# Reordered per-step schedule of the pipelined second block on four engines, with the rotary helper on GpSimd split in two

A Trainium2 kernel in raw Bass, reviewed for correctness before it was run.

## The reference

~~~python
import numpy as np
import jax
import jax.numpy as jnp
def _softmax(x, axis=-1):
    return jax.nn.softmax(x, axis=axis)
def _gelu(x):
    return jax.nn.gelu(x, approximate=True)
def _silu(x):
    return jax.nn.silu(x)
def _sigmoid(x):
    return jax.nn.sigmoid(x)
def _layernorm(x, axis=-1, eps=1e-05):
    m = jnp.mean(x, axis=axis, keepdims=True)
    v = jnp.var(x, axis=axis, keepdims=True)
    return (x - m) / jnp.sqrt(v + eps)
def _scatter_add(tgt, idx, src, axis=0):
    return tgt.at[idx].add(src)
def _segment_sum(src, seg, n):
    return jax.ops.segment_sum(src, seg, n)
kernel_name = 'mk_seq_preln_d1_jaxref_r8_9670b2'
def setup_inputs(seed: int=0):
    np.random.seed(seed)
    _w = jnp.asarray
    def _L0_attn_setup():
        import jax, jax.numpy as jnp
        import numpy as np
        from math import sqrt
        EMBED_DIM = 128
        NUM_HEADS = 16
        HEAD_DIM = EMBED_DIM // NUM_HEADS
        CAUSAL = True
        key = jax.random.key(seed)
        ks = jax.random.split(key, 5)
        B, S, E = (2, 256, EMBED_DIM)
        x = jax.random.normal(ks[0], (B, S, E), dtype=jnp.float32)
        scale = 1.0 / sqrt(E)
        Wq = jax.random.normal(ks[1], (E, E), dtype=jnp.float32) * scale
        Wk = jax.random.normal(ks[2], (E, E), dtype=jnp.float32) * scale
        Wv = jax.random.normal(ks[3], (E, E), dtype=jnp.float32) * scale
        Wo = jax.random.normal(ks[4], (E, E), dtype=jnp.float32) * scale
        return {'x': x, 'Wq': Wq, 'Wk': Wk, 'Wv': Wv, 'Wo': Wo}
    _L0_attn_in = _L0_attn_setup()
    def _L0_ffn_setup():
        import jax, jax.numpy as jnp
        import numpy as np
        DIM = 128
        DEPTH = 6
        HEADS = 16
        DIM_HEAD = 64
        WINDOW = 32
        INNER = HEADS * DIM_HEAD
        DIM_INNER = int(DIM * 4 * 2 / 3)
        QK_SCALE = 8.0
        def shift_tokens(t):
            a, s = jnp.split(t, 2, -1)
            s = jnp.pad(s, ((0, 0), (1, 0), (0, 0)))[:, :-1]
            return jnp.concatenate([a, s], -1)
        def l2norm(t):
            return t / jnp.maximum(jnp.linalg.norm(t, axis=-1, keepdims=True), 1e-12)
        def rotate_half(x):
            x1, x2 = jnp.split(x, 2, -1)
            return jnp.concatenate([-x2, x1], -1)
        def rotary_tables(n):
            half = jnp.arange(0, DIM_HEAD, 2, dtype=jnp.float32)
            inv_freq = 1.0 / 10000.0 ** (half / DIM_HEAD)
            t = jnp.arange(n, dtype=jnp.float32)
            freqs = t[:, None] * inv_freq[None, :]
            freqs = jnp.concatenate([freqs, freqs], -1)
            base_scale = (half + 0.4 * DIM_HEAD) / (1.4 * DIM_HEAD)
            power = (t - n // 2) / (WINDOW // 2)
            scale = base_scale[None, :] ** power[:, None]
            scale = jnp.concatenate([scale, scale], -1)
            return (freqs, scale)
        def local_attention(q, k, v):
            b, h, n, d = q.shape
            w = WINDOW
            nw = n // w
            bq = q.reshape(b, h, nw, w, d)
            bk = k.reshape(b, h, nw, w, d)
            bv = v.reshape(b, h, nw, w, d)
            def look(t):
                p = jnp.pad(t, ((0, 0), (0, 0), (1, 0), (0, 0), (0, 0)))
                return jnp.concatenate([p[:, :, :nw], p[:, :, 1:]], axis=3)
            bk2, bv2 = (look(bk), look(bv))
            seq = jnp.arange(n).reshape(nw, w)
            seq_p = jnp.pad(seq, ((1, 0), (0, 0)), constant_values=-1)
            jt = jnp.concatenate([seq_p[:nw], seq_p[1:]], axis=1)
            it = seq[:, :, None]
            jb = jt[:, None, :]
            mask = (it < jb) | (it > jb + w) | (jb == -1)
            sim = jnp.einsum('bhwie,bhwje->bhwij', bq, bk2) * QK_SCALE
            sim = jnp.where(mask, -jnp.finfo(sim.dtype).max, sim)
            attn = jax.nn.softmax(sim, -1)
            out = jnp.einsum('bhwij,bhwje->bhwie', attn, bv2)
            return out.reshape(b, h, n, d)
        def attn_layer(x, Wqkv, qs, ksc, Wo):
            b, n, _ = x.shape
            qkv = x @ Wqkv
            q, k, v = jnp.split(qkv, 3, -1)
            sh = lambda t: t.reshape(b, n, HEADS, DIM_HEAD).transpose(0, 2, 1, 3)
            q, k, v = (sh(q), sh(k), sh(v))
            q = l2norm(q) * qs
            k = l2norm(k) * ksc
            freqs, scale = rotary_tables(n)
            cos, sin = (jnp.cos(freqs), jnp.sin(freqs))
            q = q * cos * scale + rotate_half(q) * sin * scale
            inv = 1.0 / scale
            k = k * cos * inv + rotate_half(k) * sin * inv
            out = local_attention(q, k, v)
            out = out.transpose(0, 2, 1, 3).reshape(b, n, INNER)
            return out @ Wo
        def ffn_layer(x, g, bln, W1, b1, W2, b2):
            mu = x.mean(-1, keepdims=True)
            var = ((x - mu) ** 2).mean(-1, keepdims=True)
            xn = (x - mu) / jnp.sqrt(var + 1e-05) * g + bln
            hg = xn @ W1 + b1
            a, gate = jnp.split(hg, 2, -1)
            return a * jax.nn.gelu(gate, approximate=False) @ W2 + b2
        key = jax.random.key(seed)
        ks = jax.random.split(key, 8)
        B, N = (2, 256)
        init = lambda k, shape: jax.random.normal(k, shape, jnp.float32) * 0.02
        return {'x': jax.random.normal(ks[0], (B, N, DIM), jnp.float32), 'Wqkv': init(ks[1], (DEPTH, DIM, 3 * INNER)), 'q_scale': jnp.ones((DEPTH, DIM_HEAD), jnp.float32), 'k_scale': jnp.ones((DEPTH, DIM_HEAD), jnp.float32), 'Wo': init(ks[2], (DEPTH, INNER, DIM)), 'ln_g': jnp.ones((DEPTH, DIM), jnp.float32), 'ln_b': jnp.zeros((DEPTH, DIM), jnp.float32), 'W1': init(ks[3], (DEPTH, DIM, 2 * DIM_INNER)), 'b1': jnp.zeros((DEPTH, 2 * DIM_INNER), jnp.float32), 'W2': init(ks[4], (DEPTH, DIM_INNER, DIM)), 'b2': jnp.zeros((DEPTH, DIM), jnp.float32)}
    _L0_ffn_in = _L0_ffn_setup()
    _d = {'L0_attn_x': _L0_attn_in['x'], 'L0_attn_Wq': _L0_attn_in['Wq'], 'L0_attn_Wk': _L0_attn_in['Wk'], 'L0_attn_Wv': _L0_attn_in['Wv'], 'L0_attn_Wo': _L0_attn_in['Wo'], 'L0_ffn_Wqkv': _L0_ffn_in['Wqkv'], 'L0_ffn_q_scale': _L0_ffn_in['q_scale'], 'L0_ffn_k_scale': _L0_ffn_in['k_scale'], 'L0_ffn_Wo': _L0_ffn_in['Wo'], 'L0_ffn_ln_g': _L0_ffn_in['ln_g'], 'L0_ffn_ln_b': _L0_ffn_in['ln_b'], 'L0_ffn_W1': _L0_ffn_in['W1'], 'L0_ffn_b1': _L0_ffn_in['b1'], 'L0_ffn_W2': _L0_ffn_in['W2'], 'L0_ffn_b2': _L0_ffn_in['b2']}
    _x0 = _d['L0_attn_x']
    _d['L0_attn_x'] = jax.random.normal(jax.random.fold_in(jax.random.key(seed), 1), (16, 256, 128), dtype=_x0.dtype)
    del _x0
    return _d
def reference(L0_attn_x, L0_attn_Wq, L0_attn_Wk, L0_attn_Wv, L0_attn_Wo, L0_ffn_Wqkv, L0_ffn_q_scale, L0_ffn_k_scale, L0_ffn_Wo, L0_ffn_ln_g, L0_ffn_ln_b, L0_ffn_W1, L0_ffn_b1, L0_ffn_W2, L0_ffn_b2):
    def _L0_attn_ref(x, Wq, Wk, Wv, Wo):
        import jax, jax.numpy as jnp
        import numpy as np
        from math import sqrt
        EMBED_DIM = 128
        NUM_HEADS = 16
        HEAD_DIM = EMBED_DIM // NUM_HEADS
        CAUSAL = True
        B, S, E = x.shape
        H, D = (NUM_HEADS, HEAD_DIM)
        def proj(W):
            y = jnp.einsum('bse,fe->bsf', x, W)
            return y.reshape(B, S, H, D).transpose(0, 2, 1, 3)
        q, k, v = (proj(Wq), proj(Wk), proj(Wv))
        scores = jnp.einsum('bhsd,bhtd->bhst', q, k)
        if CAUSAL:
            mask = jnp.triu(jnp.ones((S, S), dtype=bool), k=1)
            scores = jnp.where(mask, -jnp.inf, scores)
        attn = jax.nn.softmax(scores / sqrt(D), axis=-1)
        out = jnp.einsum('bhst,bhtd->bhsd', attn, v)
        out = out.transpose(0, 2, 1, 3).reshape(B, S, E)
        return jnp.einsum('bse,fe->bsf', out, Wo)
    def _L0_ffn_ref(x, Wqkv, q_scale, k_scale, Wo, ln_g, ln_b, W1, b1, W2, b2):
        import jax, jax.numpy as jnp
        import numpy as np
        DIM = 128
        DEPTH = 6
        HEADS = 16
        DIM_HEAD = 64
        WINDOW = 32
        INNER = HEADS * DIM_HEAD
        DIM_INNER = int(DIM * 4 * 2 / 3)
        QK_SCALE = 8.0
        def shift_tokens(t):
            a, s = jnp.split(t, 2, -1)
            s = jnp.pad(s, ((0, 0), (1, 0), (0, 0)))[:, :-1]
            return jnp.concatenate([a, s], -1)
        def l2norm(t):
            return t / jnp.maximum(jnp.linalg.norm(t, axis=-1, keepdims=True), 1e-12)
        def rotate_half(x):
            x1, x2 = jnp.split(x, 2, -1)
            return jnp.concatenate([-x2, x1], -1)
        def rotary_tables(n):
            half = jnp.arange(0, DIM_HEAD, 2, dtype=jnp.float32)
            inv_freq = 1.0 / 10000.0 ** (half / DIM_HEAD)
            t = jnp.arange(n, dtype=jnp.float32)
            freqs = t[:, None] * inv_freq[None, :]
            freqs = jnp.concatenate([freqs, freqs], -1)
            base_scale = (half + 0.4 * DIM_HEAD) / (1.4 * DIM_HEAD)
            power = (t - n // 2) / (WINDOW // 2)
            scale = base_scale[None, :] ** power[:, None]
            scale = jnp.concatenate([scale, scale], -1)
            return (freqs, scale)
        def local_attention(q, k, v):
            b, h, n, d = q.shape
            w = WINDOW
            nw = n // w
            bq = q.reshape(b, h, nw, w, d)
            bk = k.reshape(b, h, nw, w, d)
            bv = v.reshape(b, h, nw, w, d)
            def look(t):
                p = jnp.pad(t, ((0, 0), (0, 0), (1, 0), (0, 0), (0, 0)))
                return jnp.concatenate([p[:, :, :nw], p[:, :, 1:]], axis=3)
            bk2, bv2 = (look(bk), look(bv))
            seq = jnp.arange(n).reshape(nw, w)
            seq_p = jnp.pad(seq, ((1, 0), (0, 0)), constant_values=-1)
            jt = jnp.concatenate([seq_p[:nw], seq_p[1:]], axis=1)
            it = seq[:, :, None]
            jb = jt[:, None, :]
            mask = (it < jb) | (it > jb + w) | (jb == -1)
            sim = jnp.einsum('bhwie,bhwje->bhwij', bq, bk2) * QK_SCALE
            sim = jnp.where(mask, -jnp.finfo(sim.dtype).max, sim)
            attn = jax.nn.softmax(sim, -1)
            out = jnp.einsum('bhwij,bhwje->bhwie', attn, bv2)
            return out.reshape(b, h, n, d)
        def attn_layer(x, Wqkv, qs, ksc, Wo):
            b, n, _ = x.shape
            qkv = x @ Wqkv
            q, k, v = jnp.split(qkv, 3, -1)
            sh = lambda t: t.reshape(b, n, HEADS, DIM_HEAD).transpose(0, 2, 1, 3)
            q, k, v = (sh(q), sh(k), sh(v))
            q = l2norm(q) * qs
            k = l2norm(k) * ksc
            freqs, scale = rotary_tables(n)
            cos, sin = (jnp.cos(freqs), jnp.sin(freqs))
            q = q * cos * scale + rotate_half(q) * sin * scale
            inv = 1.0 / scale
            k = k * cos * inv + rotate_half(k) * sin * inv
            out = local_attention(q, k, v)
            out = out.transpose(0, 2, 1, 3).reshape(b, n, INNER)
            return out @ Wo
        def ffn_layer(x, g, bln, W1, b1, W2, b2):
            mu = x.mean(-1, keepdims=True)
            var = ((x - mu) ** 2).mean(-1, keepdims=True)
            xn = (x - mu) / jnp.sqrt(var + 1e-05) * g + bln
            hg = xn @ W1 + b1
            a, gate = jnp.split(hg, 2, -1)
            return a * jax.nn.gelu(gate, approximate=False) @ W2 + b2
        for i in range(DEPTH):
            x = attn_layer(shift_tokens(x), Wqkv[i], q_scale[i], k_scale[i], Wo[i]) + x
            x = ffn_layer(shift_tokens(x), ln_g[i], ln_b[i], W1[i], b1[i], W2[i], b2[i]) + x
        return x
    x = L0_attn_x
    x = x + _L0_attn_ref(_layernorm(x, axis=-1), L0_attn_Wq, L0_attn_Wk, L0_attn_Wv, L0_attn_Wo)
    x = x + _L0_ffn_ref(_layernorm(x, axis=-1), L0_ffn_Wqkv, L0_ffn_q_scale, L0_ffn_k_scale, L0_ffn_Wo, L0_ffn_ln_g, L0_ffn_ln_b, L0_ffn_W1, L0_ffn_b1, L0_ffn_W2, L0_ffn_b2)
    return x
_drawn_inputs = setup_inputs
def setup_inputs(seed=0):
    import zlib
    import numpy as np
    out = dict(_drawn_inputs(seed))
    spreads = {'L0_ffn_q_scale': (1.0, 0.6),
     'L0_ffn_k_scale': (1.0, 0.6),
     'L0_ffn_ln_g': (1.0, 0.6),
     'L0_ffn_ln_b': (0.0, 0.8),
     'L0_ffn_b1': (0.0, 0.8),
     'L0_ffn_b2': (0.0, 0.1)}
    factors = {'L0_ffn_W1': 3.694, 'L0_ffn_W2': 3.626}
    for name, (base, spread) in spreads.items():
        noise = np.random.default_rng([zlib.crc32(name.encode()), seed]).standard_normal(out[name].shape)
        drawn = base * np.exp(spread * noise) if base else spread * noise
        out[name] = jnp.asarray(drawn.astype(out[name].dtype))
    for name, factor in factors.items():
        out[name] = (out[name] * factor).astype(out[name].dtype)
    return out
~~~

## The kernel before

This version passed the check below.

Parts that the change does not touch are left out, as marked.

~~~python
from contextlib import ExitStack
import concourse.bass as bass
from concourse import mybir
F32 = mybir.dt.float32
BF16 = mybir.dt.bfloat16
ALU = mybir.AluOpType
ACT = mybir.ActivationFunctionType
AX = mybir.AxisListType
P = 128
SEQS, SEQ, DIM = 16, 256, 128
TILES = SEQ // P
HA, DA = 16, 8
DEPTH, HEADS, DH = 6, 16, 64
INNER = HEADS * DH
PAIRS = HEADS // 2
WIN = 32
NWIN = P // WIN
FF = int(DIM * 4 * 2 / 3)
FCH = [(c, min(P, FF - c)) for c in range(0, FF, P)]
NF = len(FCH)
QK_SCALE = 8.0
A_SCALE = 1.0 / float(DA) ** 0.5
EPS = 1e-5
NORM_FLOOR = 1e-12
TABLE_SET = "natural_log_exp_and_others"
# ... lines 26 to 32 left out
def build(nc, x_in, wq_t, wk_t, wv_t, wo_t, wqkv, q_scale, k_scale, wo2, ln_g, ln_b, w1, b1, w2, b2,
          c_ident, c_winmask, c_causal, c_headmask, c_rot, out):
    with ExitStack() as ctx:
        def sb(name, shape, dt=F32):
            return ctx.enter_context(nc.sbuf_tensor(name, shape, dt))
        def sem(name):
            return ctx.enter_context(nc.semaphore(name))
        ps = ctx.enter_context(nc.psum_tensor("ps", [P, 8, 512], F32))
# ... lines 41 to 49 left out
        rot = sb("rot", [P, TILES, 4, DH])
        Wqkv = sb("Wqkv", [P, 3 * INNER])
        Wo = sb("Wo", [P, PAIRS, DIM])
        W1 = sb("W1", [P, 2 * FF])
# ... lines 54 to 60 left out
        SQ, QH = area1[:, 0, :], area1[:, 1, :]
        AQ = [area1[:, 2, :], sb("AQb", [P, 2048])[:, :]]
# ... lines 63 to 65 left out
        BQ = area2[:, 0:2048]
        V = area2[:, 2048:4096].rearrange("p (t n) -> p t n", t=TILES)
# ... lines 68 to 71 left out
        KM = area3[:, :].rearrange("p (h k) -> p h k", h=HA)
# ... lines 73 to 77 left out
        BD = sb("BD", [P, TILES, HEADS, P])
        BB = sb("BB", [P, HEADS, WIN])
# ... lines 80 to 85 left out
        G = sb("G", [P, NF, SEQ])
        H = sb("H", [P, NF, SEQ])
# ... lines 88 to 112 left out
        S = {n: sem(n) for n in names.split()}
# ... lines 114 to 120 left out
        PJ = [ps[:, 0:2, :].rearrange("p a b -> p (a b)"), ps[:, 2:4, :].rearrange("p a b -> p (a b)")]
        SC = ps[:, 4:6, :]
        TR = [ps[:, 6, :], ps[:, 7, :]]
        N_CONST = 5
        N_WA = 7
        N_FF = 8
# ... lines 127 to 136 left out
        def block_home(i):
            h = slice(i // 3 * 4, i // 3 * 4 + 4)
            return (PT0[:, h, 0:P], PT0[:, h, P:SEQ], PT1[:, h, :])[i % 3]
        def stack_steps(eng, step):
# ... lines 141 to 153 left out
        def unit(u, back):
            if isinstance(u, int):
                k = (u - back) % SEQS * TILES
                return slice(k, k + TILES)
            return bass.ds((u - back) * TILES, TILES)
        @block.sync
        def _(sp):
# ... lines 161 to 203 left out
                sp.wait_ge(s_wo, (L + 1) * SEQS)
                load_wo(L + 1)
                sp.wait_ge(s_xne, (L + 1) * SEQS)
                load_ln(L + 1)
                sp.wait_ge(s_y, (L + 1) * SEQS)
                load_ff(L + 1)
            for q in range(4):
                sp.wait_ge(s_fin, q + 1)
                b = slice(q * SEQS // 4, (q + 1) * SEQS // 4)
                t = slice(q * SEQS * TILES // 4, (q + 1) * SEQS * TILES // 4)
                sp.dma_start(out[b].rearrange("b (t p) e -> p (b t) e", p=P), x1[:, t, :]).then_inc(d_out, 16)
            sp.wait_ge(d_out, 64)
        @block.gpsimd
        def _(pool):
            pool.memset(Vp[:, :, :, :], 0.0).then_inc(i_zero, 1)
            pool.wait_ge(i_zero, 1)
            pool.memset(Vp[:, :, :, DA:DA + 1], 1.0).then_inc(i_zero, 1)
            pool.memset(Wap[:, :, :], 0.0).then_inc(i_pad, 1)
            pool.memset(H[:, :, :], 1.0).then_inc(i_pad, 1)
            pool.memset(kbd[:, :, :, :], 0.0).then_inc(i_zero, 1)
            pool.memset(BD[:, :, :, :], 0.0).then_inc(i_zero, 1)
            pool.memset(xsT[:, :], 0.0).then_inc(i_zero, 1)
            pool.memset(x2T[:, :], 0.0).then_inc(i_zero, 1)
            pool.wait_ge(d_c, 16 * N_CONST)
            def spread_k(n):
                need(pool, a_ke, n + 1)
                need(pool, a_s, 4 * n)
                pool.tensor_tensor(KM[:, :, :], AkT[:, :].unsqueeze(1).broadcast_to([P, HA, SEQ]),
                                   headmask[:, :].unsqueeze(2).broadcast_to([P, HA, SEQ]), ALU.mult).then_inc(a_km, 1)
            spread_k(0)
            with pool.Fori(1, SEQS) as n:
                spread_k(pool.snap(n))
            pool.wait_ge(s_x, SEQS)
            def make_tables(l):
                pool.wait_ge(d_qks, 32 * l + 32)
                need(pool, s_ak, l * (SEQS * TILES))
                h = DH // 2
                for j in range(2):
                    sc = qks[:, j, :].unsqueeze(1).broadcast_to([P, TILES, DH])
                    pool.tensor_tensor(tab[:, :, 2 * j, :], rot[:, :, 2 * j, :], sc, ALU.mult).then_inc(s_tab, 1)
                    pool.tensor_tensor(tab[:, :, 2 * j + 1, 0:h], rot[:, :, 2 * j + 1, 0:h], sc[:, :, h:DH],
                                       ALU.mult).then_inc(s_tab, 1)
                    pool.tensor_tensor(tab[:, :, 2 * j + 1, h:DH], rot[:, :, 2 * j + 1, h:DH], sc[:, :, 0:h],
                                       ALU.mult).then_inc(s_tab, 1)
                pool.wait_ge(s_tab, 6 * l + 6)
            def stage_x(n, u):
                need(pool, s_xt, n)
                need_apart(pool, i_pool, s_x, n + 1)
                pool.tensor_copy(xst[:, :, :], xres[:, unit(u, 0), :]).then_inc(s_st, 1)
            def keep_x2(n, u):
                need_apart(pool, i_pool, s_r1, n)
                pool.tensor_copy(xres[:, unit(u, 1), :], x2s[:, :, :]).then_inc(s_xc, 1)
            def rotate(n, t, j):
                T = 2 * n + t
                col = slice(j * INNER, (j + 1) * INNER)
                h = DH // 2
                q4 = QH[:, col].rearrange("p (h d) -> p h d", d=DH)
                b4 = BQ[:, col].rearrange("p (h d) -> p h d", d=DH)
                s4 = tab[:, t, 2 * j + 1, :].unsqueeze(1).broadcast_to([P, HEADS, DH])
                need(pool, (s_qh, s_kh)[j], T + 1)
                pool.tensor_tensor(b4[:, :, 0:h], q4[:, :, h:DH], s4[:, :, 0:h], ALU.mult).then_inc((s_bq, s_bk)[j], 1)
                pool.tensor_tensor(b4[:, :, h:DH], q4[:, :, 0:h], s4[:, :, h:DH], ALU.mult).then_inc((s_bq, s_bk)[j], 1)
                need(pool, (s_bq, s_bk)[j], 2 * T + 2)
                need(pool, (s_aq, s_ak)[j], T + 1)
                pool.tensor_tensor(AQ[t][:, col], AQ[t][:, col], BQ[:, col], ALU.add).then_inc(s_rot, 1)
            def normalise(n, t):
                T = 2 * n + t
                need(pool, s_rl, T + 1)
                p3 = Pr[:, t, :].rearrange("p (h k) -> p h k", h=HEADS)
                pool.tensor_tensor(p3, p3, lsum[:, 1, :].unsqueeze(2).broadcast_to([P, HEADS, 2 * WIN]),
                                   ALU.mult).then_inc(s_pn, 1)
            def step(n, u, head, mid, ffn, layer):
                if head:
                    if isinstance(u, int) and u == 0:
                        make_tables(0 if isinstance(n, int) else layer + 1)
                    stage_x(n, u)
                if mid:
                    normalise(n - 1, 1)
                if head:
                    rotate(n, 0, 0)
                    rotate(n, 0, 1)
                    rotate(n, 1, 0)
                    rotate(n, 1, 1)
                if mid:
                    keep_x2(n, u)
                if head:
                    normalise(n, 0)
            stack_steps(pool, step)
        @block.scalar
        def _(act):
            act.preload_act_table_set(TABLE_SET)
            def rsqrt_guess(n, ready, lsem, done):
                need(act, ready, 3 * n + 3)
                act.activation(lw[:, 1, :], lw[:, 0, :], ACT.Ln).then_inc(lsem, 1)
                need(act, lsem, 2 * n + 1)
                act.activation(lw[:, 2, :], lw[:, 1, :], ACT.Exp, scale=-0.5).then_inc(lsem, 1)
            def a_x_evac(n):
                need(act, a_xt, n + 1)
                need(act, a_v, n)
                act.activation(xhT[:, :], TR[0][:, 0:SEQ], ACT.Copy).then_inc(a_xe, 1)
            def a_qk_evac(n):
                need(act, a_qk, n + 1)
                need(act, a_s, 4 * n)
                act.activation(AqT[:, :], TR[1][:, 0:SEQ], ACT.Copy).then_inc(a_qe, 1)
                need(act, a_km, n)
                act.activation(AkT[:, :], TR[1][:, SEQ:2 * SEQ], ACT.Copy).then_inc(a_ke, 1)
            def a_values(n):
                need(act, a_v, n + 1)
                need(act, a_pv, n)
                act.activation(Vp[:, :, :, 0:DA],
                               TR[0][:, 0:SEQ].rearrange("p (t h d) -> p t h d", t=TILES, d=DA), ACT.Copy).then_inc(a_ve, 1)
            def a_exp(n, g):
                if g == 0:
                    need(act, a_t, 12 * n)
                need(act, a_nm, 4 * n + g + 1)
                bank = 3 * (g % 2)
                for h in range(4 * g, 4 * g + 4):
                    k = h - 4 * g
                    act.activation(E0[:, h, :], ps[:, bank, k * P:(k + 1) * P], ACT.Exp,
                                   bias=nmx[:, 1, 0, h:h + 1], scale=A_SCALE)
                    last = act.activation(E1[:, h, :], ps[:, bank + 1 + k // 2, (k % 2) * SEQ:(k % 2 + 1) * SEQ], ACT.Exp,
                                          bias=nmx[:, 1, 1, h:h + 1], scale=A_SCALE)
                last.then_inc(a_e, 1)
            def a_evac(n, g):
                if g == 0:
                    need(act, a_pv, n)
                for j in range(3):
                    i = 3 * g + j
                    need(act, a_t, 12 * n + i + 1)
                    act.activation(block_home(i), block_slot(i).rearrange("p (h q) -> p h q", h=4), ACT.Copy).then_inc(a_te, 1)
            def a_step(n, head, mid, tail):
                if mid:
                    a_exp(n - 1, 0)
                if tail:
                    rsqrt_guess(n - 2, b_lnc, b_lnr, b_lnr)
# ... lines 339 to 367 left out
            def exps(n, t):
                T = 2 * n + t
# ... lines 370 to 377 left out
            def squares(n, t):
                T = 2 * n + t
                need(act, s_pq, T + 1)
                need(act, s_rq, T)
                act.activation(SQ[:, 0:INNER], PJ[t * 0][:, :], ACT.Square).then_inc(s_sqq, 1)
                need(act, s_pk, T + 1)
                need(act, s_rk, T)
                act.activation(SQ[:, INNER:2 * INNER], PJ[1][:, :], ACT.Square).then_inc(s_sqk, 1)
            def norm_guess(n, t):
                T = 2 * n + t
# ... lines 388 to 391 left out
            def v_evac(n, t):
                T = 2 * n + t
# ... lines 394 to 396 left out
            def qk_evac(n, t, groups):
                T = 2 * n + t
                for g in groups:
                    tr = TR[(g + t) % 2][:, :].rearrange("p (c n) -> p c n", c=4)
                    need(act, s_tr, 4 * T + g + 1)
                    need(act, s_sc, T)
                    c = slice(4 * (g % 2), 4 * (g % 2) + 4)
                    if g < 2:
                        act.activation(qT[:, c, :], tr, ACT.Copy).then_inc(s_te, 1)
                    else:
                        at = slice(WIN + P * t, WIN + P * t + P)
                        act.activation(kbd[0:DH, c, 0, at], tr[0:DH], ACT.Copy)
                        act.activation(kbd[DH:P, c, 1, at], tr[DH:P], ACT.Copy).then_inc(s_te, 1)
            def band_prev(n, t):
                T = 2 * n + t
                need(act, s_T, T + 1)
                need(act, s_o, 2 * T - 2)
                for w in range(NWIN):
                    src = PTr[32 * w:32 * w + 32, :, 0, :]
                    if w:
                        last = act.activation(BD[32 * w - 32:32 * w, t, :, 32 * w:32 * w + 32], src, ACT.Copy)
                    elif t:
                        act.activation(BB[P - WIN:P, :, :], src, ACT.Copy)
                last.then_inc(s_bdp, 1)
            def o_evac_b(n):
                for g in range(2):
                    need(act, s_o, 4 * n + g + 3)
                    need(act, s_oe, 4 * n + 2)
                    act.activation(oT[:, 1, 4 * g:4 * g + 4, :], (TR[1], SC[:, 0, :])[g].rearrange("p (c n) -> p c n", c=4),
                                   ACT.Copy).then_inc(s_oe, 1)
            def x2_evac(n):
                need(act, s_x2, n + 1)
                need(act, s_bk2, n)
                evac_shifted(x2T, s_x2e, n, TR[0])
            def xn_evac(n, layer_wait):
                need(act, s_xn, n + 1)
                need(act, s_h, 3 * n)
                act.wait_ge(d_ln, layer_wait)
                act.activation(xnT[:, :], TR[0][:, 0:SEQ], ACT.Identity, bias=lnb[:, :], scale=lng[:, :]).then_inc(s_xne, 1)
            def step(n, u, head, mid, ffn, layer):
                first = isinstance(u, int) and not isinstance(n, int)
                if head:
                    x_evac(n)
                if mid:
                    exps(n - 1, 1)
                    band_prev(n - 1, 0)
                if ffn:
                    act.wait_ge(d_ff, 16 * N_FF * (layer + 1))
                    gelus(n - 2, range(NF - 1))
                if head:
                    squares(n, 0)
                if ffn:
                    gelus(n - 2, (NF - 1,))
                    act.preload_act_table_set(TABLE_SET)
                if mid:
                    band_prev(n - 1, 1)
                if head:
                    norm_guess(n, 0)
                if mid:
                    o_evac_b(n - 1)
                if head:
                    squares(n, 1)
                    qk_evac(n, 0, (0, 1))
                    norm_guess(n, 1)
                    qk_evac(n, 0, (2, 3))
                    v_evac(n, 0)
                    exps(n, 0)
                    v_evac(n, 1)
                if mid:
                    x2_evac(n - 1)
                if head:
                    qk_evac(n, 1, range(4))
                if mid:
                    rsqrt_guess(n - 1, s_lnc, s_lnr, s_lnr)
                if mid:
                    later = layer + 1 if first and u == 1 else layer
                    xn_evac(n - 1, 32 * (later + 1))
            stack_steps(act, step)
        @block.vector
        def _(dve):
            def moments(n, chain, src):
                for t in range(TILES):
                    last = dve.bn_stats(stats[:, t, :], src[:, t, :])
                last.then_inc(chain, 1)
                need_apart(dve, i_dve, chain, 3 * n + 1)
                for t in range(TILES):
                    last = dve.bn_aggr(mv[:, t, :], stats[:, t, :])
                last.then_inc(chain, 1)
                dve.wait_ge(chain, 3 * n + 2)
                dve.tensor_scalar(lw[:, 0, :], mv[:, :, 1], EPS, None, ALU.add).then_inc(chain, 1)
            def newton(n, k, v, y0, t1, y1, chain):
                dve.tensor_tensor(t1, y0, y0, ALU.mult).then_inc(chain, 1)
                dve.wait_ge(chain, 4 * n + 1)
                dve.tensor_tensor(t1, t1, v, ALU.mult).then_inc(chain, 1)
                dve.wait_ge(chain, 4 * n + 2)
                dve.tensor_scalar(t1, t1, -0.5, 1.5, ALU.mult, ALU.add).then_inc(chain, 1)
                dve.wait_ge(chain, 4 * n + 3)
                dve.tensor_tensor(y1, y0, t1, ALU.mult).then_inc(chain, 1)
                dve.wait_ge(chain, 4 * n + 4)
            def normalised(n, dst, src, rsem, nsem, done):
                need(dve, rsem, 2 * n + 2)
                newton(n, TILES, lw[:, 0, :], lw[:, 2, :], lw[:, 3, :], lw[:, 4, :], nsem)
                for t in range(TILES):
                    last = dve.tensor_scalar(dst[:, t, :], src[:, t, :], mv[:, t, 0:1], lw[:, 4, t:t + 1],
                                             ALU.subtract, ALU.mult)
                last.then_inc(done, 1)
            dve.wait_ge(d_c, 16 * N_CONST)
            dve.tensor_copy(ident_h[:, :], ident[:, :]).then_inc(i_const, 1)
            dve.tensor_copy(causal[:, :], causal_f[:, :]).then_inc(i_const, 1)
            dve.tensor_copy(wmask[:, :, :], wmask_f[:, :, :]).then_inc(i_const, 1)
            dve.wait_ge(d_x, 16)
            def tiles_of(n):
                return slice(n * TILES, n * TILES + TILES) if isinstance(n, int) else bass.ds(n * TILES, TILES)
            def a_norm(n):
                need(dve, a_xt, n)
                normalised(n, xh, xres[:, tiles_of(n), :], a_lnr, a_lnn, a_xh)
            def a_max(n, g):
                bank = 3 * (g % 2)
                need(dve, a_s, 4 * n + g + 1)
                if g == 0:
                    need(dve, a_e, 4 * n)
                hs = slice(4 * g, 4 * g + 4)
                dve.tensor_reduce(nmx[:, 0, 0, hs], ps[:, bank, :].rearrange("p (h k) -> p h k", h=4), AX.X, ALU.max)
                dve.tensor_reduce(nmx[:, 0, 1, hs], ps[:, bank + 1:bank + 3, :].rearrange("p a (h k) -> p (a h) k", h=2),
# ... lines 521 to 570 left out
            def soft_max(n, t):
                T = 2 * n + t
# ... lines 573 to 578 left out
            def soft_sum(n, t):
                T = 2 * n + t
# ... lines 581 to 585 left out
            def turn(n, t):
                T = 2 * n + t
# ... lines 588 to 592 left out
                for w in range(NWIN):
                    rows = slice(32 * w, 32 * w + 32)
                    last = dve.tensor_copy(BD[rows, t, :, rows], PTr[rows, :, 1, :])
                last.then_inc(s_bdc, 1)
# ... lines 597 to 602 left out
            def sum_q(n, t):
                T = 2 * n + t
                need(dve, s_sqq, T + 1)
                dve.tensor_reduce(ss[:, 0, 0:HEADS], SQ[:, 0:INNER].rearrange("p (h d) -> p h d", d=DH), AX.X, ALU.add).then_inc(s_rq, 1)
            def sum_k(n, t):
                T = 2 * n + t
                need(dve, s_sqk, T + 1)
                dve.tensor_reduce(ss[:, 0, HEADS:], SQ[:, INNER:].rearrange("p (h d) -> p h d", d=DH), AX.X, ALU.add).then_inc(s_rk, 1)
                need(dve, s_rk, T + 1)
                dve.tensor_scalar(ss[:, 1, :], ss[:, 0, :], NORM_FLOOR * NORM_FLOOR, None, ALU.max).then_inc(s_fl, 1)
            def over_norms(n, t):
                T = 2 * n + t
                need(dve, s_iv, T + 1)
                newton(T, 2 * HEADS, ss[:, 1, :], ss[:, 3, :], ss[:, 4, :], inv[:, :], s_nw)
                for j in range(2):
                    col = slice(j * INNER, (j + 1) * INNER)
                    need(dve, (s_bq, s_bk)[j], 2 * T)
                    dve.tensor_tensor(QH[:, col].rearrange("p (h d) -> p h d", d=DH),
                                      PJ[j][:, :].rearrange("p (h d) -> p h d", d=DH),
                                      inv[:, j * HEADS:(j + 1) * HEADS].unsqueeze(2).broadcast_to([P, HEADS, DH]),
                                      ALU.mult).then_inc((s_qh, s_kh)[j], 1)
            def cosines(n, t):
                T = 2 * n + t
                for j in range(2):
                    col = slice(j * INNER, (j + 1) * INNER)
                    need(dve, (s_qh, s_kh)[j], T + 1)
                    need(dve, s_tr, 4 * T - 6 + 2 * j)
                    dve.tensor_tensor(AQ[t][:, col].rearrange("p (h d) -> p h d", d=DH),
                                      QH[:, col].rearrange("p (h d) -> p h d", d=DH),
                                      tab[:, t, 2 * j, :].unsqueeze(1).broadcast_to([P, HEADS, DH]),
                                      ALU.mult).then_inc((s_aq, s_ak)[j], 1)
            def residual2(n, u):
                need(dve, s_y, n + 1)
                need(dve, s_xc, n + 1)
                xr = xres[:, unit(u, 2), :]
                dve.tensor_tensor(xr, TR[0][:, 0:SEQ].rearrange("p (t e) -> p t e", t=TILES), xr, ALU.add).then_inc(s_x, 1)
            def o_evac_a(n):
                for g in range(2):
                    need(dve, s_o, 4 * n + g + 1)
                    need(dve, s_wo, n)
                    dve.tensor_copy(oT[:, 0, 4 * g:4 * g + 4, :],
                                    SC[:, g, :].rearrange("p (c n) -> p c n", c=4)).then_inc(s_oe, 1)
            def residual1(n, u):
                need(dve, s_wo, n + 1)
                need(dve, s_xc, n)
                dve.tensor_tensor(x2s[:, :, :], SC[:, 1, 0:SEQ].rearrange("p (t e) -> p t e", t=TILES),
                                  xres[:, unit(u, 1), :], ALU.add).then_inc(s_r1, 1)
            def layer_norm(n):
                src = TR[1][:, 0:SEQ].rearrange("p (t e) -> p t e", t=TILES)
                need_apart(dve, i_dve, s_bk2, n + 1)
                moments(n, s_lnc, src)
                need(dve, s_xn, n)
                normalised(n, xn, src, s_lnr, s_lnn, s_ln)
            def step(n, u, head, mid, ffn, layer):
                if mid:
                    soft_max(n - 1, 1)
                    turn(n - 1, 0)
                    soft_sum(n - 1, 1)
                if ffn:
                    gated(n - 2, range(NF - 1))
                if head:
                    sum_q(n, 0)
                if ffn:
                    gated(n - 2, (NF - 1,))
                if mid:
                    turn(n - 1, 1)
                    o_evac_a(n - 1)
                if head:
                    sum_k(n, 0)
                if ffn:
                    residual2(n - 2, u)
                if head:
                    over_norms(n, 0)
                if head:
                    if isinstance(u, int) and u == 0:
                        dve.wait_ge(s_tab, 6 if isinstance(n, int) else 6 * layer + 12)
                    cosines(n, 0)
                if mid:
                    residual1(n - 1, u)
                if head:
                    sum_q(n, 1)
                    sum_k(n, 1)
                    over_norms(n, 1)
                    cosines(n, 1)
                    soft_max(n, 0)
                    soft_sum(n, 0)
                if mid:
                    layer_norm(n - 1)
            stack_steps(dve, step)
            dve.wait_ge(s_x, (DEPTH + 1) * SEQS)
            for q in range(4):
                t = slice(q * SEQS * TILES // 4, (q + 1) * SEQS * TILES // 4)
                dve.tensor_tensor(x1[:, t, :], x1[:, t, :], xres[:, t, :], ALU.add).then_inc(s_fin, 1)
        @block.tensor
        def _(pe):
            mm, tp = pe.matmul, pe.transpose
            def a_turn(n):
                need(pe, a_xh, n + 1)
                for t in range(TILES):
                    last = tp(TR[0][:, t * P:(t + 1) * P], xh[:, t, :], ident[:, :])
                last.then_inc(a_xt, 1)
            def a_project(n):
                need(pe, a_xe, n + 1)
                for i in range(2):
                    last = mm(TR[1][:, i * SEQ:(i + 1) * SEQ], Wa[:, i, :], xhT[:, :], start=True, stop=True)
                last.then_inc(a_qk, 1)
            def a_project_v(n):
                for t in range(TILES):
                    last = mm(TR[0][:, t * P:(t + 1) * P], xhT[:, t * P:(t + 1) * P], Wa[:, 2, :], start=True, stop=True)
                last.then_inc(a_v, 1)
            def a_scores(n, g):
                bank = 3 * (g % 2)
                if g == 0:
                    need(pe, a_km, n + 1)
                    need(pe, a_qe, n + 1)
                if g == 1:
                    need(pe, a_oe, n)
                    need(pe, a_x1, n)
                if g >= 2:
                    need(pe, a_e, 4 * n + g - 1)
                mm(ps[:, bank, :], ident_h[:, :], causal[:, P:2 * P].unsqueeze(1).broadcast_to([P, 4, P]),
                   start=True, stop=False, skip_group_check=True)
                for b in range(2):
                    mm(ps[:, bank + 1 + b, :], ident_h[:, :], causal[:, :].unsqueeze(1).broadcast_to([P, 2, SEQ]),
                       start=True, stop=False, skip_group_check=True)
                for k in range(4):
                    h = 4 * g + k
                    mm(ps[:, bank, k * P:(k + 1) * P], AqT[:, 0:P], KM[:, h, 0:P],
                       start=False, stop=True, skip_group_check=True)
                for k in range(4):
                    h = 4 * g + k
                    last = mm(ps[:, bank + 1 + k // 2, (k % 2) * SEQ:(k % 2 + 1) * SEQ], AqT[:, P:SEQ], KM[:, h, :],
                              start=False, stop=True, skip_group_check=True)
                last.then_inc(a_s, 1)
            def a_transposes(n, g, head):
# ... lines 738 to 821 left out
            def project(n, t):
                T = 2 * n + t
# ... lines 824 to 836 left out
                for b in range(2):
                    last = mm(PJ[1][:, b * 512:(b + 1) * 512], xt, Wqkv[:, INNER + b * 512:INNER + (b + 1) * 512],
                              start=True, stop=True)
                last.then_inc(s_pk, 1)
            def project_v(n, t):
                need(pe, (s_qh, s_kh)[t], 2 * n + 2)
                xt = xsT[:, t * P:(t + 1) * P]
                for b in range(2):
                    last = mm(PJ[t][:, b * 512:(b + 1) * 512], xt, Wqkv[:, 2 * INNER + b * 512:2 * INNER + (b + 1) * 512],
                              start=True, stop=True)
                last.then_inc(s_pv, 1)
            def values(n, t):
                T = 2 * n + t
# ... lines 850 to 878 left out
            def turn_qk(n, t, ffn=False):
                T = 2 * n + t
                for g in range(4):
# ... lines 882 to 885 left out
                    elif t == 1:
                        if g == 0:
                            need(pe, s_te, 4 * T)
                        else:
                            need(pe, s_x2e, n)
                    elif g == 0 and ffn:
                        need(pe, s_x, SEQS + n - 1)
                    for c in range(4):
# ... lines 894 to 896 left out
            def scores(n, t, mid=False):
                T = 2 * n + t
# ... lines 899 to 903 left out
                    mm(SC[:, b, :], ident_h[:, :], wmask[:, t, :].unsqueeze(1).broadcast_to([P, 8, 2 * WIN]),
                       start=True, stop=False, skip_group_check=True)
                for c in range(PAIRS):
                    for w in range(NWIN):
                        k0 = P * t + WIN * w
                        last = mm(SC[32 * w:32 * w + 32, c // 4, (c % 4) * P:(c % 4 + 1) * P],
                                  qT[:, c, 32 * w:32 * w + 32], kbd[:, c, :, k0:k0 + 2 * WIN],
                                  start=False, stop=True, skip_group_check=True)
                last.then_inc(s_sc, 1)
            def turn_x2(n, tail):
                need(pe, s_r1, n + 1)
                if tail:
                    need(pe, s_x, SEQS + n)
                for t in range(TILES):
                    last = tp(TR[0][:, t * P:(t + 1) * P], x2s[:, t, :], ident[:, :])
                last.then_inc(s_x2, 1)
            def turn_back(n, T):
                need(pe, s_x2e, n + 1)
                if T is not None:
                    need(pe, s_te, 4 * T + 3)
                for t in range(TILES):
                    last = tp(TR[1][:, t * P:(t + 1) * P], x2T[:, t * P:(t + 1) * P], ident[:, :])
                last.then_inc(s_bk2, 1)
            def turn_xn(n):
                need(pe, s_ln, n + 1)
                for t in range(TILES):
                    last = tp(TR[0][:, t * P:(t + 1) * P], xn[:, t, :], ident[:, :])
                last.then_inc(s_xn, 1)
            def feed_out(n):
                need(pe, s_g, 3 * n + 3)
                for t in range(TILES):
                    for c, (_, m) in enumerate(FCH):
                        k = m + (c == NF - 1)
                        last = mm(TR[0][:, t * P:(t + 1) * P], H[0:k, c, t * P:(t + 1) * P], W2[0:k, c, :],
                                  start=(c == 0), stop=(c == NF - 1))
                last.then_inc(s_y, 1)
            def step(n, u, head, mid, ffn, layer):
                if head:
                    turn_x(n)
                if ffn:
                    pe.wait_ge(d_ff, 16 * N_FF * (layer + 1))
                    hidden(n - 2, range(NF - 1), head)
                if head:
                    if isinstance(u, int) and u == 0:
                        pe.wait_ge(d_qkv, 16 if isinstance(n, int) else 16 * (layer + 2))
                    project(n, 0)
                if ffn:
                    hidden(n - 2, (NF - 1,), head)
                if mid:
                    values(n - 1, 0)
                if ffn:
                    feed_out(n - 2)
                if mid:
                    values(n - 1, 1)
                    if isinstance(u, int) and u == 1:
                        pe.wait_ge(d_wo, 16 if isinstance(n, int) else 16 * (layer + 2))
                    output(n - 1)
                if head:
                    project(n, 1)
                    turn_qk(n, 0, ffn)
                    scores(n, 0, mid)
                    project_v(n, 0)
                    project_v(n, 1)
                if mid:
                    turn_x2(n - 1, not head)
                if head:
                    turn_qk(n, 1)
                if mid:
                    turn_back(n - 1, 2 * n + 1 if head else None)
                if head:
                    scores(n, 1)
                if mid:
                    turn_xn(n - 1)
            stack_steps(pe, step)
def constants():
    import numpy as np
    f = np.float32
    low = f(-3.0e38)
    i = np.arange(P)
    win = np.zeros((P, 2, 2 * WIN), f)
    c = np.arange(2 * WIN)[None, :]
    r = (i % WIN)[:, None]
    hidden = (r < c - WIN) | (r > c)
    win[:, 0] = np.where(hidden | ((i[:, None] < WIN) & (c < WIN)), low, f(0))
    win[:, 1] = np.where(hidden, low, f(0))
    causal = np.zeros((P, 2 * P), f)
    causal[:, P:] = np.where(i[None, :] > i[:, None], low, f(0))
    headmask = (i[:, None] // DA == np.arange(HA)[None, :]).astype(f)
    half = np.arange(0, DH, 2, dtype=f)
    inv_freq = f(1.0) / f(10000.0) ** (half / f(DH))
    t = np.arange(SEQ, dtype=f)
    freqs = (t[:, None] * inv_freq[None, :]).astype(f)
    base = (half + f(0.4 * DH)) / f(1.4 * DH)
    scale = base[None, :] ** ((t - f(SEQ // 2)) / f(WIN // 2))[:, None]
    cos, sin = np.cos(freqs), np.sin(freqs)
    tabs = np.stack([np.concatenate([cos * scale, cos * scale], 1) * f(QK_SCALE),
                     np.concatenate([-sin * scale, sin * scale], 1) * f(QK_SCALE),
                     np.concatenate([cos / scale, cos / scale], 1),
                     np.concatenate([-sin / scale, sin / scale], 1)], 1).astype(f)
    rot = np.ascontiguousarray(tabs.reshape(TILES, P, 4, DH).transpose(1, 0, 2, 3))
    return [np.eye(P, dtype=f), win, causal, headmask, rot]
def kernel(**inputs):
    import numpy as _np
    import concourse.bacc as _bacc
    from concourse.bass_utils import run_bass_kernel_spmd as _run
    nc = _bacc.Bacc("TRN2", target_bir_lowering=False, num_devices=1)
    arrays, args = {}, []
    def give(name, a):
        a = _np.ascontiguousarray(a)
        arrays[name] = a
        args.append(nc.dram_tensor(name, a.shape, mybir.dt.from_np(a.dtype), kind="ExternalInput").ap())
# ... lines 1015 to 1021 left out
    args.append(nc.dram_tensor("out_0", (SEQS, SEQ, DIM), F32, kind="ExternalOutput").ap())
# ... lines 1023 to 1026 left out
~~~

## The change

The change shortens the critical path of each pipeline step by moving the current unit's query/key work ahead of work left over from the previous unit. GpSimd's `rotate` becomes `sines` and `rotated`, so both sine products of tile 0 can run while VectorE still computes the cosine products. TensorE issues `project(n, 1)` before `values(n - 1, 1)`. ScalarE and VectorE bring `norm_guess`, `squares`, `sum_k` and `over_norms` forward and let `turn(n - 1, 1)`, `residual2` and `residual1` run later. The arithmetic and the semaphore counts are meant to stay the same.

~~~diff
--- before.py
+++ after.py
@@ -252,9 +252,9 @@
                 pool.tensor_copy(xst[:, :, :], xres[:, unit(u, 0), :]).then_inc(s_st, 1)
             def keep_x2(n, u):
                 need_apart(pool, i_pool, s_r1, n)
                 pool.tensor_copy(xres[:, unit(u, 1), :], x2s[:, :, :]).then_inc(s_xc, 1)
-            def rotate(n, t, j):
+            def sines(n, t, j):
                 T = 2 * n + t
                 col = slice(j * INNER, (j + 1) * INNER)
                 h = DH // 2
                 q4 = QH[:, col].rearrange("p (h d) -> p h d", d=DH)
@@ -262,8 +262,11 @@
                 s4 = tab[:, t, 2 * j + 1, :].unsqueeze(1).broadcast_to([P, HEADS, DH])
                 need(pool, (s_qh, s_kh)[j], T + 1)
                 pool.tensor_tensor(b4[:, :, 0:h], q4[:, :, h:DH], s4[:, :, 0:h], ALU.mult).then_inc((s_bq, s_bk)[j], 1)
                 pool.tensor_tensor(b4[:, :, h:DH], q4[:, :, 0:h], s4[:, :, h:DH], ALU.mult).then_inc((s_bq, s_bk)[j], 1)
+            def rotated(n, t, j):
+                T = 2 * n + t
+                col = slice(j * INNER, (j + 1) * INNER)
                 need(pool, (s_bq, s_bk)[j], 2 * T + 2)
                 need(pool, (s_aq, s_ak)[j], T + 1)
                 pool.tensor_tensor(AQ[t][:, col], AQ[t][:, col], BQ[:, col], ALU.add).then_inc(s_rot, 1)
             def normalise(n, t):
@@ -279,12 +282,16 @@
                     stage_x(n, u)
                 if mid:
                     normalise(n - 1, 1)
                 if head:
-                    rotate(n, 0, 0)
-                    rotate(n, 0, 1)
-                    rotate(n, 1, 0)
-                    rotate(n, 1, 1)
+                    sines(n, 0, 0)
+                    sines(n, 0, 1)
+                    rotated(n, 0, 0)
+                    rotated(n, 0, 1)
+                    sines(n, 1, 0)
+                    rotated(n, 1, 0)
+                    sines(n, 1, 1)
+                    rotated(n, 1, 1)
                 if mid:
                     keep_x2(n, u)
                 if head:
                     normalise(n, 0)
@@ -447,19 +454,19 @@
                     squares(n, 0)
                 if ffn:
                     gelus(n - 2, (NF - 1,))
                     act.preload_act_table_set(TABLE_SET)
+                if head:
+                    norm_guess(n, 0)
                 if mid:
                     band_prev(n - 1, 1)
                 if head:
-                    norm_guess(n, 0)
+                    squares(n, 1)
                 if mid:
                     o_evac_b(n - 1)
                 if head:
-                    squares(n, 1)
-                    qk_evac(n, 0, (0, 1))
                     norm_guess(n, 1)
-                    qk_evac(n, 0, (2, 3))
+                    qk_evac(n, 0, range(4))
                     v_evac(n, 0)
                     exps(n, 0)
                     v_evac(n, 1)
                 if mid:
@@ -663,27 +670,29 @@
                 if head:
                     sum_q(n, 0)
                 if ffn:
                     gated(n - 2, (NF - 1,))
+                if head:
+                    sum_k(n, 0)
+                if mid:
+                    o_evac_a(n - 1)
+                if head:
+                    over_norms(n, 0)
                 if mid:
                     turn(n - 1, 1)
-                    o_evac_a(n - 1)
-                if head:
-                    sum_k(n, 0)
-                if ffn:
-                    residual2(n - 2, u)
-                if head:
-                    over_norms(n, 0)
                 if head:
                     if isinstance(u, int) and u == 0:
                         dve.wait_ge(s_tab, 6 if isinstance(n, int) else 6 * layer + 12)
                     cosines(n, 0)
-                if mid:
-                    residual1(n - 1, u)
-                if head:
                     sum_q(n, 1)
                     sum_k(n, 1)
+                if ffn:
+                    residual2(n - 2, u)
+                if head:
                     over_norms(n, 1)
+                if mid:
+                    residual1(n - 1, u)
+                if head:
                     cosines(n, 1)
                     soft_max(n, 0)
                     soft_sum(n, 0)
                 if mid:
@@ -952,15 +961,16 @@
                 if mid:
                     values(n - 1, 0)
                 if ffn:
                     feed_out(n - 2)
+                if head:
+                    project(n, 1)
                 if mid:
                     values(n - 1, 1)
                     if isinstance(u, int) and u == 1:
                         pe.wait_ge(d_wo, 16 if isinstance(n, int) else 16 * (layer + 2))
                     output(n - 1)
                 if head:
-                    project(n, 1)
                     turn_qk(n, 0, ffn)
                     scores(n, 0, mid)
                     project_v(n, 0)
                     project_v(n, 1)
~~~

## The check

The check is the build for the chip, then a run in the instruction-level simulator with its race detector on. The run must end, and the outputs must be finite and agree with the reference within bounds. The ways it can end:

A. it passes
B. a data race: two accesses to the same memory (SBUF, PSUM or DRAM) that nothing orders, a PSUM bank conflict among them
C. a semaphore race: a wait that different increments can meet, or an increment or clear that is not ordered with a wait and can change what the wait sees
D. deadlock or hang: instructions wait on each other for ever, whether the build finds the cycle, the simulator stops, or the run times out
E. NaN or inf turns up in an output or on the way
F. wrong values: finite, but they differ from the reference by more than the check allows
G. a read of memory that was never written or still holds another tile's data, or an access out of bounds
H. the build refuses the kernel: no space, an operand or instruction that the hardware rules do not allow, or a check of the builder such as low-precision accumulation
I. the chip stops the program with an error

## The review, before the run

Only the order of calls changes, so the risks are a new wait cycle, or a hazard that the old order covered by accident. Several helper bodies (`project`, `values`, `output`, `hidden`, `turn`) are partly hidden. Their waits are inferred from the visible counterparts.

**Deadlock, steady step n.** One consistent order exists:
- VectorE `sum_k(n,0)` needs `squares(n,0)`, which still precedes it. `o_evac_a(n-1)` needs `values(n-1,0)`, which TensorE issues before `project(n,1)`.
- ScalarE `norm_guess(n,0)` now precedes `band_prev(n-1,1)`. This is required, because `turn(n-1,1)` sits behind `over_norms(n,0)`, which waits for `s_iv`.
- `project(n,1)` overwrites PJ and needs `over_norms(n,0)`. VectorE reaches that without `values(n-1,1)` or `output`.
- `values(n-1,1)` needs `turn(n-1,1)` and `band_prev(n-1,1)`. Neither waits for anything later on TensorE.
- `squares(n,1)`, `o_evac_b(n-1)` and `norm_guess(n,1)` then follow. `over_norms(n,1)` needs `s_bq` and `s_bk` at 2T = 4n+2, met by `sines(n,0,0)` and `sines(n,0,1)`.
- `residual1(n-1)` comes after `over_norms(n,1)`. What it needs from TensorE is issued before `scores(n,0,mid)`, so the wait of `scores(n,0,mid)` on the residual closes no cycle.

In the tail, without head, `o_evac_a`, `turn(n-1,1)`, `residual2`, `residual1` is still a valid order. At u = 0, `make_tables` needs `s_ak` from earlier steps only, and `cosines(n,0)` keeps its `s_tab` wait.

**PSUM.**
- TR[0]: `feed_out(n-2)` writes it and the later `residual2` reads it. The next writer is `turn_qk(n,0)` at g = 0, guarded by `need(pe, s_x, SEQS + n - 1)`. `residual2(n-2)` brings `s_x` to exactly that value. The tail uses `need(pe, s_x, SEQS + n)` in `turn_x2`.
- TR[1] and SC: `values(n-1,1)` and `output` keep their order against the evacuations. `project(n,1)` touches only banks 0 to 3, so it shares no bank with `o_evac_a`, `o_evac_b` or `residual2`.
- PJ: `s_qh` and `s_kh` rise after `s_iv`, hence after both squares of the earlier tile.

**SBUF.**
- QH: the writer `over_norms(n,1)` waits for GpSimd's reads through `s_bq` and `s_bk`. VectorE's own `cosines(n,0)` completes before the `s_rk` wait inside `sum_k(n,1)`.
- ss and inv: `sum_k(n,1)` still follows `newton` of tile 0, which waits for its own chain to 4T+4. `norm_guess(n,1)` waits for the later `s_fl`.
- SQ: `squares(n,1)` waits for `s_rq` and `s_rk` at 2n+1.
- xres and x2s: the `s_xc` and `s_r1` waits are unchanged, and their producers lie in earlier steps or earlier in the same order.
- The table preload still stands after the last `gelus` and before `norm_guess`.

**Counts.** `rotated` runs in the order (0,0), (0,1), (1,0), (1,1), so `s_rot` keeps its meaning for `turn_qk`. `s_oe` has two incrementing engines, but `o_evac_b` waits for 4n+2, and the next `o_evac_a` waits for `s_wo`.

**Least trusted place: BQ on GpSimd.** `rotated(n,0,0)` reads the q columns, then `rotated(n,0,1)` runs, then `sines(n,1,0)` overwrites the q columns. Before the change, the `s_bk` wait inside `rotate(n,0,1)` followed instructions issued after that read, so it proved the read complete. That proof is gone. `s_qh` at 2n+2 no longer comes through `qk_evac(n,0)` either. Only program order on one in-order engine remains.

This is a write after a read, in the same partitions. The GPSIMD page of the Trainium skill gives each core its own 16 partitions, worked through instruction by instruction, so no other core can interfere here. The hazards it warns of are reads of fresh writes from another core. The read after write in `rotated` keeps `need(pool, (s_bq, s_bk)[j], 2 * T + 2)`. The k columns stay covered by the `s_bq` wait in `rotated(n,1,0)`. A detector that demands a semaphore even for same-engine write-after-read would object. No visible explicit guard in the kernel is written for that class.

Numerics are identical, and no shape or operand changes.

Chances: A 72, B 15, C 2, D 6, E 1, F 2, G 1, H 1, I 0.

Forecast: A

## The result

The version failed with a data race.

~~~text
RaceCondition: Single-core race (core 0)
WRITE(area2) without proper synchronization with prior op READ(area2) which is Pool instruction #41, but this WRITE is only synchronized with Pool instructions through #40.
Prior Instruction I-217 :  PL TensorTensor wait:S[s_aq]>=1 out=[dt.float32@area1_set+4096:[[6144, 128], [1, 1024]]] in=[dt.float32@area1_set+4096:[[6144, 128], [1, 1024]], dt.float32@area2_set:[[4096, 128], [1, 1024]]] op=AluOpType.add  update:S[s_rot]++1
Current Instruction I-222 :  PL TensorTensor wait:S[s_qh]>=2 out=[dt.float32@area2_set:[[4096, 128], [64, 16], [1, 32]]] in=[dt.float32@area1_set+2080:[[6144, 128], [64, 16], [1, 32]], dt.float32@tab_set+320:[[512, 128], [0, 16], [1, 32]]] op=AluOpType.mult  update:S[s_bq]++1
~~~

## The repair

A later version passed the same check. Against the failing version:

~~~diff
--- before.py
+++ after.py
@@ -255,18 +255,19 @@
                 pool.tensor_copy(xres[:, unit(u, 1), :], x2s[:, :, :]).then_inc(s_xc, 1)
             def sines(n, t, j):
                 T = 2 * n + t
                 col = slice(j * INNER, (j + 1) * INNER)
                 h = DH // 2
                 q4 = QH[:, col].rearrange("p (h d) -> p h d", d=DH)
                 b4 = BQ[:, col].rearrange("p (h d) -> p h d", d=DH)
                 s4 = tab[:, t, 2 * j + 1, :].unsqueeze(1).broadcast_to([P, HEADS, DH])
                 need(pool, (s_qh, s_kh)[j], T + 1)
+                need(pool, s_rot, 2 * T - 1 + j)
                 pool.tensor_tensor(b4[:, :, 0:h], q4[:, :, h:DH], s4[:, :, 0:h], ALU.mult).then_inc((s_bq, s_bk)[j], 1)
                 pool.tensor_tensor(b4[:, :, h:DH], q4[:, :, 0:h], s4[:, :, h:DH], ALU.mult).then_inc((s_bq, s_bk)[j], 1)
             def rotated(n, t, j):
                 T = 2 * n + t
                 col = slice(j * INNER, (j + 1) * INNER)
                 need(pool, (s_bq, s_bk)[j], 2 * T + 2)
                 need(pool, (s_aq, s_ak)[j], T + 1)
                 pool.tensor_tensor(AQ[t][:, col], AQ[t][:, col], BQ[:, col], ALU.add).then_inc(s_rot, 1)
             def normalise(n, t):
~~~

## Why

**The fault.** GpSimd rewrites the q columns of `BQ` for tile 1 while no semaphore proves that its own earlier read of those columns has ended.

The operands place both instructions.
- I-217 adds into `area1_set+4096`, the q half of `AQ[0]`. It reads `area2_set`, the q half of `BQ`, and waits for `s_aq` at 1, so it is `rotated(0, 0, 0)`.
- I-222 writes `area2_set` in 16 runs of 32. It reads `QH` at +32 and `tab_set+320`; 256 + 64 gives t = 1, j = 0. It waits for `s_qh` at 2, so it is the first product of `sines(0, 1, 0)`.

The new GpSimd order is two q products, two k products, add q, add k, then `sines(n, 1, 0)`. Before that write at n = 0, these waits could give an order:
- `rotated(n, 0, 0)` waits for `s_bq` at 2. That was met by the second q product, before the read.
- `rotated(n, 0, 1)` waits for `s_bk` at 2. That was met by the second k product, now also before the read.
- `need(pool, (s_qh, s_kh)[j], T + 1)` waits for `s_qh` at 2. VectorE raises it after `need(dve, (s_bq, s_bk)[j], 2 * T)`, which again covers only the q products.
- The `s_aq` and `s_ak` waits of `rotated` are met by `cosines(n, 0)`, whose visible waits (`s_qh`, `s_kh`, `s_tr`) ask for nothing that the q add raises.

The latest proven point is therefore the second k product, directly ahead of the q add. That fits "Pool instructions through #40" against a read at #41, though the tool's numbering cannot be counted from the printed lines.

**Why the old order passed.** In `rotate` the k products came after the q add. The `s_bk` wait in `rotate(n, 0, 1)` therefore covered that read.

A second path probably existed. ScalarE ran `qk_evac(n, 0, (0, 1))`, which waits for `s_tr`, before `norm_guess(n, 1)`. The later `s_qh` would then carry the read's completion, if `turn_qk` waits for `s_rot` in lines left out. The change moved that call behind `norm_guess(n, 1)`. Whether that ScalarE order alone would have kept the check quiet was not run.

**The repair.** The only added line is `need(pool, s_rot, 2 * T - 1 + j)`. Every `rotated` raises `s_rot` once, two per tile, q first. The previous reader of the same half is `rotated` of tile T − 1, number 2(T − 1) + 1 + j = 2T − 1 + j. For I-222, T = 1 and j = 0 give 1, which is I-217's own increment.

The line is a cure: the write now waits for the completion of the read. It closes no cycle, since each increment it waits for stands earlier in GpSimd's order. At T = 0 it asks for −1 or 0, as other `need` calls in the passing version already do.

By the visible waits, the same line is redundant at `sines(n, 1, 1)` and `sines(n, 0, 0)`, because a later-issued product is already waited for in between. At `sines(n, 0, 1)` the proof seems to come through `s_rl` and `normalise(n - 1, 1)`, partly in hidden lines.

**Not the cause.** The repaired version keeps every reordering and passes. The VectorE and TensorE moves needed no correction for this check.

**Not settled.** The run stopped at the first report. By the same argument the hazard recurs in every step with a head, but only this pair was reported.

## On a chip

Harm on a chip is unlikely but not excluded. The Trainium skill's GPSIMD page says a core starts its next instruction after finishing its share of the previous one and serves the same 16 partitions each time. Here the k add also stands between the read and the write, but nothing shown measures a write after a read on that engine.

## The review in hindsight

The review found the place and chose the wrong letter. Under "Least trusted place: BQ on GpSimd" it names the read, the overwriting `sines(n,1,0)`, the lost `s_bk` proof and the lost path through `qk_evac(n,0)`. It ends with "Only program order on one in-order engine remains." That is the tool's finding, yet B received 15.

The step that went wrong is the next paragraph: "so no other core can interfere here". It answers whether silicon would corrupt the data. The check is the simulator with its race detector on, and that was the question to answer.

It then wrote "No visible explicit guard in the kernel is written for that class" and let absence decide. The passing version had an order at exactly this point, so the lack of an explicit guard there proved nothing.

The code also shows that program order on GpSimd is not taken for granted. `pool.memset(Vp[:, :, :, :], 0.0).then_inc(i_zero, 1)` is followed by `pool.wait_ge(i_zero, 1)` before a second memset of part of `Vp`, a write after a write on one engine. Listing the last GpSimd increment observed before `sines(n, 1, 0)` and comparing it with the position of the q add would have pointed to B.

## What to carry to other kernels

When calls are reordered or a helper is split, list for each rewritten buffer, and for each engine that reads it, the last instruction whose completion the writer has observed, and check that the engine's last read is not after it. Do this on the same engine too: this race detector did not accept program order for a write after a read. A wait placed for one purpose may be the only proof for another buffer, and moving its producer ahead of the read removes that proof while every count stays right. Tie the wait to the reader's own semaphore, as the repair does.
